# A change to a kernel

A Trainium2 kernel in raw Bass. Each change is traced through the code before it is run; then its result is given, and at the end why.

## The inputs

From the reference program:

~~~python
kernel_name = 'mk_adaln_d1_jaxref_r8_70c74a'
_drawn_inputs = setup_inputs
def setup_inputs(seed: int=0):
    np.random.seed(seed)
    _w = jnp.asarray
    def _L0_attn_setup():
        import math
        import jax, jax.numpy as jnp
        import numpy as np
        HEADS = 16
        key = jax.random.key(seed)
        k1, k2, k3, k4, k5 = jax.random.split(key, 5)
        B, S, D = (2, 256, 128)
        return {'x': jax.random.normal(k1, (B, S, D), dtype=jnp.float32), 'Wqkv': jax.random.normal(k2, (3 * D, D), dtype=jnp.float32) * (1.0 / math.sqrt(D)), 'bqkv': jax.random.normal(k3, (3 * D,), dtype=jnp.float32) * 0.02, 'Wo': jax.random.normal(k4, (D, D), dtype=jnp.float32) * (1.0 / math.sqrt(D)), 'bo': jax.random.normal(k5, (D,), dtype=jnp.float32) * 0.02}
    _L0_attn_in = _L0_attn_setup()
    def _L0_ffn_setup():
        import jax, jax.numpy as jnp
        import numpy as np
        K_TOP = 2
        key = jax.random.key(seed)
        k1, k2, k3 = jax.random.split(key, 3)
        B, S, H, E = (4, 256, 128, 8)
        hidden_states = jax.random.normal(k1, (B, S, H), dtype=jnp.float32)
        router_w = jax.random.normal(k2, (E, H), dtype=jnp.float32) * 0.02
        expert_weights = jax.random.normal(k3, (E, H, H), dtype=jnp.float32) * 0.02
        return {'hidden_states': hidden_states, 'router_w': router_w, 'expert_weights': expert_weights}
    _L0_ffn_in = _L0_ffn_setup()
    _L0_c = _w((lambda *s: np.random.randn(*s).astype(np.float32) * 0.05)(4, 128))
    _L0_wmod = _w((lambda *s: np.random.randn(*s).astype(np.float32) * 0.05)(128, 6 * 128) * 128 ** (-0.5))
    _d = {'L0_attn_x': _L0_attn_in['x'], 'L0_attn_Wqkv': _L0_attn_in['Wqkv'], 'L0_attn_bqkv': _L0_attn_in['bqkv'], 'L0_attn_Wo': _L0_attn_in['Wo'], 'L0_attn_bo': _L0_attn_in['bo'], 'L0_ffn_router_w': _L0_ffn_in['router_w'], 'L0_ffn_expert_weights': _L0_ffn_in['expert_weights'], 'L0_c': _L0_c, 'L0_wmod': _L0_wmod}
    _x0 = _d['L0_attn_x']
    _d['L0_attn_x'] = jax.random.normal(jax.random.fold_in(jax.random.key(seed), 1), (4, 1024, 128), dtype=_x0.dtype)
    del _x0
    return _d
def setup_inputs(seed=0):
    import zlib
    import numpy as np
    out = dict(_drawn_inputs(seed))
    spreads = {}
    factors = {'L0_attn_bqkv': 26.499, 'L0_attn_bo': 8.0}
    for name, (base, spread) in spreads.items():
        noise = np.random.default_rng([zlib.crc32(name.encode()), seed]).standard_normal(out[name].shape)
        drawn = base * np.exp(spread * noise) if base else spread * noise
        out[name] = jnp.asarray(drawn.astype(out[name].dtype))
    for name, factor in factors.items():
        out[name] = (out[name] * factor).astype(out[name].dtype)
    return out
~~~

## The kernel

This version passes the check below. Parts that the changes do not touch are left out, as marked.

~~~python
from contextlib import ExitStack
import concourse.bass as bass
from concourse import mybir
ALU = mybir.AluOpType
ACT = mybir.ActivationFunctionType
AX = mybir.AxisListType
F32 = mybir.dt.float32
F32R = mybir.dt.float32r
U32 = mybir.dt.uint32
I32 = mybir.dt.int32
P = 128
HEADS = 16
PARTS = 3
EPS = 1e-5
TOP_EPS = 1e-6
GATE_MIN = 0.25
NORM2_MAX = 214.0
VALUE_SCALE = 2.0 ** -16
SETUP_CT, SETUP_SILU, SETUP_WQKV, SETUP_MOD, SETUP_COLUMNS, SETUP_GATES, SETUP_ALL = 1, 4, 5, 6, 10, 11, 12
def reached(eng, sem, count):
    if not isinstance(count, int) or count > 0:
        eng.wait_ge(sem, count)
# ... lines 23 to 27 left out
def spread(ap, axis, n):
    ap = ap.unsqueeze(axis)
    shape = list(ap.shape)
    shape[axis] = n
    return ap.broadcast_to(shape)
def adaln_block(nc, x, Wqkv, bqkv, Wo, bo, router_w, expert_w, c, wmod, out):
    B, S, D = x.shape
    hd = D // HEADS
    J = HEADS
    R = S // HEADS
    G = P // R
    T = B * S // P
    TB = S // P
    NE = router_w.shape[0]
    TOK = R * J
    KT = TOK // P
    HALF = TOK // 2
# ... lines 45 to 48 left out
    PIECES = ((0, 2), (2, 4), (4, 6), (6, 8))
    assert D == P and hd == 8 and G == 2 and HALF == 512 and T % 2 == 0 and T > 8
    x_tiles = x.rearrange("b s d -> (b s) d").rearrange("(t p) d -> p t d", p=P)
    out_tiles = out.rearrange("b s d -> (b s) d").rearrange("(t p) d -> t p d", p=P)
# ... lines 53 to 55 left out
    with ExitStack() as ctx:
        def sb(name, shape, dt=F32):
            return ctx.enter_context(nc.sbuf_tensor(name, shape, dt))
        def sem(name):
            return ctx.enter_context(nc.semaphore(name))
        x_all = sb("x_all", [P, T, D])
        out_all = sb("out_all", [P, T, D])
        ident = sb("ident", [P, P])
# ... lines 64 to 86 left out
        gates = sb("gates", [P, B, D])
# ... lines 88 to 91 left out
        expert_ids = sb("expert_ids", [P, NE])
# ... lines 93 to 123 left out
        x_gated = sb("x_gated", [P, D])
        x1 = sb("x1", [P, 2, D])
        stats2 = sb("stats2", [P, 6])
        moments2 = sb("moments2", [P, 2])
# ... lines 128 to 134 stand in the diff
        router_sum = sb("router_sum", [P, 1])
        router_inv = sb("router_inv", [P, 1])
        router_p = sb("router_p", [P, NE])
        top_p = sb("top_p", [P, 8])
        top_id = sb("top_id", [P, 8], U32)
        top_idf = sb("top_idf", [P, 8])
# ... lines 141 to 143 left out
        pair_w = sb("pair_w", [P, 2])
        pair_pw = sb("pair_pw", [P, 2])
        bias_w = sb("bias_w", [P, 1])
        coef0 = sb("coef0", [P, NE])
        coef1 = sb("coef1", [P, NE])
        coef = sb("coef", [P, NE])
        weighted = sb("weighted", [P, 2, NE, D])
# ... lines 151 to 157 stand in the diff
        ps_scores = ctx.enter_context(nc.psum_tensor("ps_scores", [P, SLOTS, TOK], F32))
        ps_attn = ctx.enter_context(nc.psum_tensor("ps_attn", [P, 512], F32))
        ps_side = ctx.enter_context(nc.psum_tensor("ps_side", [P, 512], F32))
# ... lines 161 to 164 left out
        out_stored = sem("out_stored")
# ... lines 166 to 171 left out
        names = """
            stats1_done moments1_done var1_done rstd1_done xhat_done xhatT_done hT_done qk_ps_done v_ps_done
            qkT_done qk_hi_done qk_parts_done values_done
            squares_done norms_done norm_max_done normT_done norm_top_done bounded_done
            attn_saved sums_inv_done valsT_done attn_proj_done x_gated_done x1_done
            stats2_done moments2_done var2_done rstd2_done x1hat_done x1hatT_done h2T_done logits_done
# ... lines 178 to 184 stand in the diff
        probs_ready = [[sem(f"probs_ready_{k}_{g}") for g in range(G)] for k in range(KT)]
        pv_done = [sem(f"pv_done_{k}") for k in range(KT)]
        experts_done = [sem(f"experts_done_{n}") for n in range(4)]
        weighted_done = [sem(f"weighted_done_{n}") for n in range(4)]
        M_PE, M_DVE = G * KT + 1, G * KT + 3 + 2 * G
# ... lines 190 to 204 left out
            return t * n if isinstance(t, int) else eng.to_reg(t * n)
        def batch_of(eng, t):
            return t // TB if isinstance(t, int) else eng.snap(t // TB, min_val=0, max_val=B - 1)
# ... lines 208 to 220 stand in the diff
            reached(eng, q_loaded, loaded_before)
            rows = qk_parts[:, 0].bitcast(F32).rearrange("p a (g r) -> p a g r", g=G)
            for copy, a in enumerate((0, 1, 0)):
                if copy in copies:
                    eng.dma_start(q_scr[:, copy].rearrange("g d h i r -> (d h i) g r"), rows[:, a]).then_inc(q_written, 16)
        def read_q(eng, n1, parity, stacks=range(4)):
# ... lines 227 to 237 left out
        def store(eng, y1, y):
            reached(eng, ev["out_done"], y1)
            src = out_all[:, y, :] if isinstance(y, int) else out_all[:, bass.ds(y, 1), :]
            dst = out_tiles[y] if isinstance(y, int) else out_tiles[bass.ds(y, 1)]
            if isinstance(y, int):
                eng.dma_start(dst, src).then_inc(out_stored, 16)
            else:
                eng.dma_start(dst.rearrange("t p d -> p t d"), src).then_inc(out_stored, 16)
        def write_attn(eng, w1, rows):
            loaded_before = times(eng, plus(eng, w1, -1), 32)
            reached(eng, ev["attn_saved"], w1)
            reached(eng, a_loaded, loaded_before)
            for n in rows:
                g, h, q = n // 2, n % 2, 32 * n
                eng.dma_start(a_scr[8 * h:8 * h + 8, :, g, :].rearrange("j m r -> m j r"), attn[q:q + hd + 1]).then_inc(a_written, 16)
        block = ctx.enter_context(nc.Block())
        @block.sync
        def _(sp):
# ... lines 256 to 275 left out
            def read_k(n1, parity):
# ... lines 277 to 279 left out
                for g in range(G):
                    rows = k_scr[g].rearrange("a (d j) r -> (a d) (j r)", d=hd)
                    for h in range(2):
                        p0 = 64 * g + 32 * h
                        sp.dma_start(key_stack[p0:p0 + 32, parity].bitcast(F32).rearrange("p j r -> p (j r)"),
                                     spread(rows, 1, 2)).then_inc(k_loaded, 16)
            def prologue():
# ... lines 287 to 290 left out
                sp.dma_start(experts_in[:], expert_w.rearrange("e h o -> h e o")).then_inc(experts_loaded, 16)
# ... lines 292 to 295 left out
            def read_attn(w1):
                vals_before = times(sp, plus(sp, w1, -1), 1)
                written = times(sp, w1, 64)
                reached(sp, a_written, written)
                reached(sp, ev["valsT_done"], vals_before)
                rows = a_scr.rearrange("j m g r -> j m (g r)")
# ... lines 302 to 307 stand in the diff
                    n1 = plus(sp, t, 3)
                    write_k(n1)
                    write_q(sp, n1)
                    read_k(n1, parity)
                    read_q(sp, n1, parity)
# ... lines 313 to 320 stand in the diff
            g = nc.gpsimd
            g.memset(ident[:], 0.0).then_inc(ident0, 1)
            pool.wait_ge(ident0, 1)
            g.affine_select(out=ident[:], in_=ident[:], compare_op=ALU.not_equal, fill=1.0, base=0,
# ... lines 325 to 330 left out
            def rstd(u1, stats, var_eps, out_, done_in, done_var, done_out):
                reached_apart(pool, ev[done_in], u1, x_rest, 16)
                g.tensor_scalar(var_eps[:], stats[:, 1:2], EPS, 1.0, ALU.add, ALU.mult).then_inc(ev[done_var], 1)
                reached(pool, ev[done_var], u1)
                g.tensor_tensor(out_[:], var_eps[:], minus_half[:], ALU.pow).then_inc(ev[done_out], 1)
            def squares_of_tile(u1):
                reached(pool, ev["qkT_done"], u1)
                flat, src = squares[:].rearrange("p c t -> p (c t)"), qkT[:].rearrange("p c t -> p (c t)")
                g.tensor_tensor(flat, src, src, ALU.mult).then_inc(ev["squares_done"], 1)
# ... lines 340 to 344 left out
            def gated_x(y, y1):
# ... lines 346 to 348 left out
                dst = x_gated[:] if isinstance(y, int) else x_gated[:].rearrange("p (a d) -> p a d", a=1)
# ... lines 350 to 353 left out
            def router_tail(y1):
                reached_apart(pool, ev["pair_w_done"], y1, x_rest, 16)
                g.tensor_scalar(coef0[:], expert_ids[:], top_idf[:, 0:1], pair_w[:, 0:1], ALU.is_equal, ALU.mult)\
                    .then_inc(ev["coef0_done"], 1)
                g.tensor_scalar(coef1[:], expert_ids[:], top_idf[:, 1:2], pair_w[:, 1:2], ALU.is_equal, ALU.mult)\
                    .then_inc(ev["coef1_done"], 1)
            def router_coef(y1):
                weighted_before = times(pool, plus(pool, y1, -1), 1)
                reached(pool, ev["coef0_done"], y1)
                reached(pool, ev["coef1_done"], y1)
                reached(pool, weighted_done[3], weighted_before)
                g.tensor_tensor(coef[:], coef0[:], coef1[:], ALU.add).then_inc(ev["coef_done"], 1)
            def mix_eight(y1, ring):
                reached(pool, weighted_done[2], y1)
                reached(pool, weighted_done[3], y1)
                g.tensor_tensor(mix4[:], weighted[:, ring, 0:4, :], weighted[:, ring, 4:8, :], ALU.add).then_inc(ev["mix4_done"], 1)
                reached(pool, ev["mix4_done"], y1)
                g.tensor_tensor(mix2[:], mix4[:, 0:2, :], mix4[:, 2:4, :], ALU.add).then_inc(ev["mix2_done"], 1)
            def mix_two(y, y1, ring):
                reached(pool, ev["mix2_done"], y1)
                g.tensor_tensor(mixed[:], mix2[:, 0, :], mix2[:, 1, :], ALU.add).then_inc(ev["mixed_done"], 1)
                reached(pool, ev["mixed_done"], y1)
                reached(pool, ev["base_done"], y1)
                if isinstance(y, int):
                    g.tensor_tensor(out_all[:, y, :], base[:, ring, :], mixed[:], ALU.add).then_inc(ev["out_done"], 1)
                else:
                    g.tensor_tensor(out_all[:, bass.ds(y, 1), :], base[:, ring:ring + 1, :],
                                    mixed[:].rearrange("p (a d) -> p a d", a=1), ALU.add).then_inc(ev["out_done"], 1)
# ... lines 382 to 401 left out
            rstd(1, moments1, var_eps1, rstd1, "moments1_done", "var1_done", "rstd1_done")
            reached(pool, ev["qk_parts_done"], 1)
            squares_of_tile(1)
            for n1 in (2, 3):
# ... lines 406 to 418 stand in the diff
            nc.scalar.activation(c_exp[:], cT[:], ACT.Exp, scale=-1.0).then_inc(setup_act, 1)
            def router(y1):
                reached(act, ev["logits0_done"], y1)
                nc.scalar.activation(router_exp[:], logits0[:], ACT.Exp).then_inc(ev["router_exp_done"], 1)
            def tile(t, parity, before, after):
                t1 = plus(act, t, 1)
                for k in range(KT):
                    for g in range(G):
                        reached(act, scores_ready[k][g], t1)
# ... lines 428 to 436 stand in the diff
                if before == 4:
# ... lines 438 to 456 stand in the diff
                nc.scalar.activation(attn[:, 0:4].rearrange("p j r -> p (j r)"), ps_attn[:, 0:4 * R], ACT.Copy)\
# ... lines 458 to 481 stand in the diff
                for _ in range(n):
                    nc.tensor.matmul(dst, ident[:], ident[:], start=True, stop=True)
            def modulation(chunk):
                return nc.tensor.matmul(ps_attn[:, chunk * B:(chunk + 1) * B], wmod_in[:, chunk * D:(chunk + 1) * D],
                                        siluT[:], start=True, stop=True)
            def setup_first():
# ... lines 488 to 490 left out
                nc.tensor.transpose(ps_attn[:, 0:B], c_in[:], ident[0:B, 0:B]).then_inc(setup_pe, 1)
                keep_warm(3)
                pe.wait_ge(w_loaded, 16)
                for k in range(3):
                    mm = nc.tensor.transpose(ps_scores[:, 2, k * P:(k + 1) * P], wqkv_in[:, k, :], ident[:])
                mm.then_inc(setup_pe, 1)
# ... lines 497 to 509 left out
            def setup_gates(k):
                pe.wait_ge(setup_dve, SETUP_COLUMNS)
                for b in range(B):
                    mm = nc.tensor.matmul(ps_side[:, b * D:(b + 1) * D], gate_cols[:, k * B + b:k * B + b + 1].broadcast_to([P, P]),
# ... lines 514 to 518 left out
            def a_project_qk(n1, ring):
                reached(pe, ev["hT_done"], n1)
                for c in range(2):
                    mm = nc.tensor.matmul(ps_side[:, c * P:(c + 1) * P], wqkT[:, c, :], hT[:, ring, :], start=True, stop=True)
                mm.then_inc(ev["qk_ps_done"], 1)
            def a_project_v(ps, u1, ring):
                for n in range(G):
                    for odd in range(2):
                        mm = nc.tensor.matmul(ps[odd * R:(odd + 1) * R, n * R:(n + 1) * R],
# ... lines 528 to 530 left out
            def a_norms(ps, n1):
                reached(pe, ev["squares_done"], n1)
                for n in range(2):
                    mm = nc.tensor.matmul(ps[:, n * J:(n + 1) * J], squares[:, n, :], head_sum[:], start=True, stop=True)
# ... lines 535 to 591 left out
            def c_project(ps, y1, b):
                reached_apart(pe, ev["valsT_done"], y1, setup_dve, SETUP_ALL)
                rhs = wo_gated[:, b, :] if isinstance(b, int) else wo_gated[:, bass.ds(b, 1), :].rearrange("p a d -> p (a d)")
                nc.tensor.matmul(ps[:, 0:P], valsT[:], rhs, start=True, stop=True).then_inc(ev["attn_proj_done"], 1)
            def c_transpose(ps, y1):
                reached(pe, ev["x1hat_done"], y1)
                nc.tensor.transpose(ps[:, 0:P], x1hat[:], ident[:]).then_inc(ev["x1hatT_done"], 1)
            def c_logits(ps, y1, ring):
                reached(pe, ev["h2T_done"], y1)
                nc.tensor.matmul(ps[:, P:P + NE], h2T[:, ring, :], routerT[:], start=True, stop=True)\
                    .then_inc(ev["logits_done"], 1)
            def c_experts(ps, y, b, ring, piece):
                e0, e1 = PIECES[piece]
# ... lines 605 to 650 left out
            def side2(ps, at, batch, parity, before, after, past):
                if after >= 2:
# ... lines 653 to 658 stand in the diff
                if past < 3 <= before:
                    reached(pe, weighted_done[0], at[-2])
                elif before < 2:
                    reached(pe, ev["values_done"], at[2])
                elif after >= 2:
                    reached(pe, ev["qkT_done"], at[3])
# ... lines 665 to 676 stand in the diff
                return at, batch
            def between_sides(at, parity, before, k, exact):
# ... lines 679 to 686 left out
            def tile(t, parity, before, after):
# ... lines 688 to 704 left out
                for k in range(0, KT, 2):
# ... lines 706 to 718 left out
                    if k == 6:
                        drained2(at, before, after, 0)
                        side3(ps_side, at, batch, parity, before, after, 0)
                    with pe.If(flag == 0):
                        between_sides(at, parity, before, k + 1, True)
# ... lines 724 to 749 stand in the diff
                for g in range(G):
# ... lines 751 to 787 stand in the diff
            pe.wait_ge(setup_dve, SETUP_WQKV)
            a_project_qk(1, 0)
# ... lines 790 to 805 left out
        def _(dve):
            v = nc.vector
            def step(ins):
                step.n += 1
                ins.then_inc(setup_dve, 1)
# ... lines 811 to 820 left out
            def a_xhat(z, z1):
# ... lines 822 to 824 left out
                dst = xhat[:] if isinstance(z, int) else xhat[:].rearrange("p (a d) -> p a d", a=1)
# ... lines 826 to 881 left out
            def c_save(y1):
# ... lines 883 to 885 left out
                v.tensor_copy(attn[:].rearrange("p j r -> p (j r)"), ps_attn[:]).then_inc(ev["attn_saved"], 1)
            def c_vals(y1):
                loaded = times(dve, y1, 32)
                reached(dve, a_loaded, loaded)
                v.reciprocal(sums_inv[:], sums[:]).then_inc(ev["sums_inv_done"], 1)
                reached(dve, ev["sums_inv_done"], y1)
                v.tensor_tensor(valsT[:], attnT[:], sums_inv[:], ALU.mult).then_inc(ev["valsT_done"], 1)
            def c_x1(ps, y1, ring):
                reached(dve, ev["attn_proj_done"], y1)
                reached(dve, ev["x_gated_done"], y1)
                v.tensor_tensor(x1[:, ring, :], ps[:, 0:P], x_gated[:], ALU.add).then_inc(ev["x1_done"], 1)
                reached(dve, ev["x1_done"], y1)
                v.bn_stats(stats2[:], x1[:, ring, :]).then_inc(ev["stats2_done"], 1)
                reached_apart(dve, ev["stats2_done"], y1, x_rest, 16)
                v.bn_aggr(moments2[:], stats2[:]).then_inc(ev["moments2_done"], 1)
            def c_x1hat(y1, ring):
                reached(dve, ev["rstd2_done"], y1)
# ... lines 903 to 912 stand in the diff
                logits = ps[:, P:P + NE]
                reached_apart(dve, ev["logits_done"], y1, x_rest, 16)
                v.max(top_logits[:], logits).then_inc(ev["top_logits_done"], 1)
                reached(dve, ev["top_logits_done"], y1)
                v.tensor_scalar(logits0[:], logits, top_logits[:, 0:1], None, ALU.subtract).then_inc(ev["logits0_done"], 1)
            def c_router_top(y1):
# ... lines 919 to 921 left out
                v.tensor_reduce(router_sum[:], router_exp[:], AX.X, ALU.add).then_inc(ev["router_sum_done"], 1)
                reached(dve, ev["router_sum_done"], y1)
                v.reciprocal(router_inv[:], router_sum[:]).then_inc(ev["router_inv_done"], 1)
                reached(dve, ev["router_inv_done"], y1)
                v.tensor_scalar(router_p[:], router_exp[:], router_inv[:], None, ALU.mult).then_inc(ev["router_p_done"], 1)
# ... lines 927 to 929 left out
                v.max_index(top_id[:], top_p[:], router_p[:]).then_inc(ev["top_id_done"], 1)
                v.tensor_tensor(pair_sum[:], top_p[:, 0:1], top_p[:, 1:2], ALU.add).then_inc(ev["pair_sum_done"], 1)
                reached(dve, ev["top_id_done"], y1)
                v.tensor_copy(top_idf[:], top_id[:]).then_inc(ev["top_idf_done"], 1)
                reached(dve, ev["pair_sum_done"], y1)
                v.tensor_scalar(pair_eps[:], pair_sum[:], TOP_EPS, None, ALU.add).then_inc(ev["pair_eps_done"], 1)
            def c_router_weights(y1):
                reached(dve, ev["pair_eps_done"], y1)
                v.reciprocal(pair_inv[:], pair_eps[:]).then_inc(ev["pair_inv_done"], 1)
                reached(dve, ev["pair_inv_done"], y1)
                reached(dve, ev["top_idf_done"], y1)
                v.tensor_scalar(pair_w[:], top_p[:, 0:2], pair_inv[:], None, ALU.mult).then_inc(ev["pair_w_done"], 1)
            def c_router_base(y, y1, ring):
# ... lines 943 to 953 left out
            def c_weigh(ps, y1, ring, piece):
                e0, e1 = PIECES[piece]
# ... lines 956 to 995 left out
            def tile(banks, t, parity, before, after, past):
# ... lines 997 to 1034 left out
                    a_xhat(at[3], at[4])
                written2(at, before, after, past)
                if after >= 2:
# ... lines 1038 to 1047 stand in the diff
                if after >= 2:
# ... lines 1049 to 1062 stand in the diff
                reached(dve, ev["last_inv_done"], 1)
                v.tensor_tensor(last_rows[:], LAST_ROWS[:, :, :, 0:hd], spread(last_inv[:], 3, hd), ALU.mult)\
                    .then_inc(ev["last_rows_done"], 1)
# ... lines 1066 to 1118 stand in the diff
                return v.tensor_scalar(dst, src, float(k % 2), None, ALU.add)
            def prologue():
                a_hT(0, 1, 0)
# ... lines 1122 to 1138 left out
            def head_sums():
                dve.wait_ge(ident_ready, 1)
                v.tensor_reduce(head_rows[:], ident[:].rearrange("p (d j) -> p j d", d=hd), AX.X, ALU.add).then_inc(dve_consts, 1)
# ... lines 1142 to 1166 left out
            def value_bias():
                dve.wait_ge(bqkv_loaded, 16)
                bq = bqkv_rows[:].rearrange("p (k o c d) -> p o k c d", o=2, c=3, d=hd)
                for odd in range(2):
                    ins = v.tensor_scalar(bv[odd * R:(odd + 1) * R], bq[odd * R:(odd + 1) * R, odd, :, 2, :], VALUE_SCALE, None, ALU.mult)
# ... lines 1172 to 1212 left out
~~~

## The check

Each version is built for the chip and then run in the instruction-level simulator with its race detector on. The run must end, and the outputs must be finite and agree with the reference within bounds. A version can fail by a data race, a semaphore race, a deadlock, NaN or inf, wrong values, a read of memory that it has not written, or a refusal by the build. The simulator fills memory that was never written with NaN and refuses most reads of bytes that still belong to an earlier tile.

## Change 1, to the kernel above

~~~diff
--- before.py
+++ after.py
@@ -128,7 +128,7 @@
         var_eps2 = sb("var_eps2", [P, 1])
         rstd2 = sb("rstd2", [P, 1])
         x1hat = sb("x1hat", [P, D])
-        h2T = sb("h2T", [P, 2, P])
+        h2T = sb("h2T", [P, 4, P])
         top_logits = sb("top_logits", [P, 8])
         logits0 = sb("logits0", [P, NE])
         router_exp = sb("router_exp", [P, NE])
@@ -151,7 +151,28 @@
         mix4 = sb("mix4", [P, 4, D])
         mix2 = sb("mix2", [P, 2, D])
         mixed = sb("mixed", [P, D])
-        coef_last = sb("coef_last", [P, NE])
+        coef_tail = sb("coef_tail", [P, 3, NE])
+        tail_top = sb("tail_top", [P, 8])
+        tail_logits = sb("tail_logits", [P, 2, NE])
+        tail_ids = sb("tail_ids", [P, 8], U32)
+        tail_pair = sb("tail_pair", [P, 2, NE])
+        tail_mask = sb("tail_mask", [P, 2, NE])
+        tail_parts = sb("tail_parts", [P, 2, 2, NE])
+        tail_sums = sb("tail_sums", [P, 2])
+        tail_inv = sb("tail_inv", [P, 2, 2])
+        bias_p = sb("bias_p", [P, NE])
+        bias_pp = sb("bias_pp", [P, NE])
+        bias_4 = sb("bias_4", [P, 4])
+        bias_2 = sb("bias_2", [P, 2])
+        bias_1 = sb("bias_1", [P, 1])
+        bias_tail = sb("bias_tail", [P, 2])
+        weighted_t2 = sb("weighted_t2", [P, NE, D])
+        weighted_t1 = sb("weighted_t1", [P, 4, D])
+        gate_bias = sb("gate_bias", [P, 2, D])
+        acc_t1 = sb("acc_t1", [P, 4, D])
+        pairs_t3 = sb("pairs_t3", [P, 2, 2, D])
+        four_t3 = sb("four_t3", [P, 2, D])
+        sum_t3 = sb("sum_t3", [P, D])
         last_inv = sb("last_inv", [R, 2 * G, JH])
         last_rows = sb("last_rows", [R, 2 * G, JH, hd])
         base = sb("base", [P, 2, D])
@@ -178,7 +199,9 @@
             top_logits_done logits0_done router_exp_done router_sum_done router_inv_done router_p_done top_p_done top_id_done
             top_idf_done pair_sum_done pair_eps_done pair_inv_done pair_w_done pair_pw_done bias_w_done
             coef0_done coef1_done coef_done
-            attn_half_saved last_rowsT_done last_inv_done last_rows_done last_valsT_done experts_summed base_done mix4_done mix2_done mixed_done out_done
+            attn_half_saved last_rowsT_done last_inv_done last_rows_done last_valsT_done base_done
+            tail_router_steps tail_logits_done tail_exp_done tail_mask_done tail_inv_done tail_coef_done bias_steps
+            bias_tail_done gate_bias_done sum_t3_steps weighted_t1_done acc_t1_done sum_t2_done sum_t1_done tail_out_done mix4_done mix2_done mixed_done out_done
         """.split()
         ev = {n: sem(n) for n in names}
         scores_ready = [[sem(f"scores_ready_{k}_{g}") for g in range(G)] for k in range(KT)]
@@ -208,13 +231,12 @@
         def tail_bank(n):
             return ps_scores[:, n // 2, (n % 2) * HALF:(n % 2 + 1) * HALF]
         TAIL_BANKS = {(T - 4, 2): 0, (T - 4, 3): 1, (T - 3, 0): 2, (T - 3, 1): 3, (T - 3, 2): 0, (T - 3, 3): 1,
-                      (T - 2, 0): 2, (T - 2, 1): 3, (T - 2, 2): 0, (T - 2, 3): 1, (T - 1, 1): 2, (T - 1, 2): 3, (T - 1, 3): 0}
+                      (T - 2, 0): 4, (T - 2, 1): 5, (T - 2, 2): 2, (T - 2, 3): 3, (T - 1, 1): 1, (T - 1, 2): 0, (T - 1, 3): 4}
         LAST_ROWS = ps_scores[0:R, 2, :].rearrange("r (i n m) -> r n i m", i=JH, n=2 * G)
         def tail_piece(y, piece):
             return ps_side if (y, piece) == (T - 1, 0) else tail_bank(TAIL_BANKS[y, piece])
-        def tail_sum(y):
-            place = (y - (T - 4)) // 2
-            return tail_bank(4 + y % 2)[:, place * D:(place + 1) * D]
+        ROUTER_STEPS, BIAS_STEPS = 5, 5
+        SUM_T2, SUM_T1 = tail_bank(5)[:, 0:D], tail_bank(2)[:, 0:D]
         def write_q(eng, n1, copies=range(3)):
             loaded_before = times(eng, plus(eng, n1, -1), 64)
             reached(eng, ev["qk_parts_done"], n1)
@@ -302,6 +324,8 @@
                 sp.dma_start(sums[:], rows[:, hd:hd + 1].broadcast_to([J, hd, P])).then_inc(a_loaded, 16)
                 sp.dma_start(attnT[:], rows[:, 0:hd]).then_inc(a_loaded, 16)
             def tile(t, parity, before, after):
+                if after == 0:
+                    write_attn(sp, t, range(4))
                 if before:
                     read_attn(t)
                 if after >= 2:
@@ -313,8 +337,10 @@
             prologue()
             sp.dma_start(x_all[:, 4:T, :], x_tiles[:, 4:T, :]).then_inc(x_rest, 16)
             tiles(sp, tile)
-            for y in range(T - 4, T - 1):
-                store(sp, y + 1, y)
+            store(sp, T - 3, T - 4)
+            for n, y in enumerate(range(T - 3, T)):
+                reached(sp, ev["tail_out_done"], n + 1)
+                sp.dma_start(out_tiles[y], out_all[:, y, :]).then_inc(out_stored, 16)
             sp.wait_ge(out_stored, 16 * T)
         @block.gpsimd
         def _(pool):
@@ -406,13 +432,35 @@
                 rstd(n1, moments1, var_eps1, rstd1, "moments1_done", "var1_done", "rstd1_done")
             squares_of_tile(2)
             tiles(pool, body)
+            def coef_of_third_last():
+                reached(pool, ev["coef0_done"], T - 2)
+                reached(pool, ev["coef1_done"], T - 2)
+                g.tensor_tensor(coef_tail[:, 0, :], coef0[:], coef1[:], ALU.add).then_inc(ev["coef_done"], 1)
+            def tail_bias(r):
+                reached(pool, ev["tail_exp_done"], r + 1)
+                reached(pool, ev["tail_mask_done"], r + 1)
+                g.tensor_tensor(bias_p[:], tail_parts[:, r, 0, :], tail_mask[:, r, :], ALU.mult).then_inc(ev["bias_steps"], 1)
+                reached(pool, ev["bias_steps"], BIAS_STEPS * r + 1)
+                g.tensor_tensor(bias_pp[:], bias_p[:], tail_parts[:, r, 0, :], ALU.mult).then_inc(ev["bias_steps"], 1)
+                reached(pool, ev["bias_steps"], BIAS_STEPS * r + 2)
+                g.tensor_tensor(bias_4[:], bias_pp[:, 0:4], bias_pp[:, 4:8], ALU.add).then_inc(ev["bias_steps"], 1)
+                reached(pool, ev["bias_steps"], BIAS_STEPS * r + 3)
+                g.tensor_tensor(bias_2[:], bias_4[:, 0:2], bias_4[:, 2:4], ALU.add).then_inc(ev["bias_steps"], 1)
+                reached(pool, ev["bias_steps"], BIAS_STEPS * r + 4)
+                g.tensor_tensor(bias_1[:], bias_2[:, 0:1], bias_2[:, 1:2], ALU.add).then_inc(ev["bias_steps"], 1)
+                reached(pool, ev["bias_steps"], BIAS_STEPS * r + 5)
+                reached(pool, ev["tail_inv_done"], r + 1)
+                g.tensor_scalar(bias_tail[:, r:r + 1], bias_1[:], tail_inv[:, r, 0:1], tail_inv[:, r, 1:2], ALU.mult, ALU.mult)\
+                    .then_inc(ev["bias_tail_done"], 1)
+            rstd(T - 1, moments2, var_eps2, rstd2, "moments2_done", "var2_done", "rstd2_done")
             router_tail(T - 2)
-            rstd(T - 1, moments2, var_eps2, rstd2, "moments2_done", "var2_done", "rstd2_done")
-            router_coef(T - 2)
+            coef_of_third_last()
             gated_x(T - 1, T)
+            mix_eight(T - 3, 0)
             rstd(T, moments2, var_eps2, rstd2, "moments2_done", "var2_done", "rstd2_done")
-            router_tail(T - 1)
-            router_coef(T - 1)
+            tail_bias(0)
+            mix_two(T - 4, T - 3, 0)
+            tail_bias(1)
         @block.scalar
         def _(act):
             act.wait_ge(setup_dve, SETUP_CT)
@@ -428,9 +476,9 @@
                         reached(act, pv_done[(k - RING) % KT], t if k < RING else t1)
                         nc.scalar.activation(probs[:, k % RING, g, :], ps_scores[:, slot(k, g), :], ACT.Exp, scale=SCALE)\
                             .then_inc(probs_ready[k][g], 1)
-                        if before and 5 <= k * G + g < 9:
+                        if before and after and 5 <= k * G + g < 9:
                             write_attn(act, t, (k * G + g - 5,))
-                        if after == 0 and k == KT - 1 and g == 0:
+                        if after == 0 and k == 4 and g == 1:
                             router(t - 1)
                     if k == 0 and before >= 3:
                         router(plus(act, t, -2))
@@ -438,19 +486,28 @@
                     store(act, plus(act, t, -3), plus(act, t, -4))
             write_q(act, 1, (0, 1))
             read_q(act, 1, 0, (0, 1, 2))
-            def weigh(y, piece):
-                y1, ring, ps, (e0, e1) = y + 1, y % 2, tail_piece(y, piece), PIECES[piece]
-                factors = coef_last if y == T - 1 else coef
-                reached(act, experts_done[piece], y1)
-                reached(act, ev["coef_done"], y1)
-                if y < T - 2:
-                    reached(act, ev["mix4_done"], y1 - 2)
-                else:
-                    reached(act, ev["experts_summed"], y - (T - 3))
+            def weigh(y, piece, dst, factors, factors_done, factors_count):
+                e0, e1 = PIECES[piece]
+                reached(act, experts_done[piece], y + 1)
+                reached(act, ev[factors_done], factors_count)
                 for e in range(e0, e1):
-                    ins = nc.scalar.activation(weighted[:, ring, e, :], ps[:, 4 * P - (e1 - e) * D:4 * P - (e1 - e - 1) * D], ACT.Copy,
-                                               scale=factors[:, e:e + 1])
+                    ins = nc.scalar.activation(dst[:, e, :], tail_piece(y, piece)[:, 4 * P - (e1 - e) * D:4 * P - (e1 - e - 1) * D],
+                                               ACT.Copy, scale=factors[:, e:e + 1])
                 ins.then_inc(weighted_done[piece], 1)
+            def weigh_last(piece):
+                e0, e1 = PIECES[piece]
+                reached(act, experts_done[piece], T)
+                reached(act, ev["tail_coef_done"], 2)
+                for e in range(e0, e1):
+                    nc.scalar.activation(weighted_t1[:, e - 4, :], tail_piece(T - 1, piece)[:, 4 * P - (e1 - e) * D:4 * P - (e1 - e - 1) * D],
+                                         ACT.Copy, scale=coef_tail[:, 2, e:e + 1]).then_inc(ev["weighted_t1_done"], 1)
+            def exp_tail(r):
+                reached(act, ev["tail_logits_done"], r + 1)
+                nc.scalar.activation(tail_parts[:, r, 0, :], tail_logits[:, r, :], ACT.Exp).then_inc(ev["tail_exp_done"], 1)
+            def weigh_gates(r):
+                reached(act, ev["bias_tail_done"], r + 1)
+                nc.scalar.activation(gate_bias[:, r, :], gates[:, (T - 2 + r) // TB, :], ACT.Copy, scale=bias_tail[:, r:r + 1])\
+                    .then_inc(ev["gate_bias_done"], 1)
             def save():
                 reached(act, pv_done[KT - 1], T)
                 reached(act, a_written, 64 * (T - 1))
@@ -458,24 +515,20 @@
                     .then_inc(ev["attn_half_saved"], 1)
                 nc.scalar.activation(attn[:, 4:8].rearrange("p j r -> p (j r)"), ps_attn[:, 4 * R:8 * R], ACT.Copy)\
                     .then_inc(ev["attn_saved"], 1)
-            def store_last():
-                reached(act, ev["out_done"], T)
-                act.dma_start(out_tiles[T - 1], out_all[:, T - 1, :]).then_inc(out_stored, 16)
             tiles(act, tile)
             save()
-            weigh(T - 4, 2)
-            weigh(T - 4, 3)
-            weigh(T - 3, 0)
-            weigh(T - 3, 1)
-            weigh(T - 3, 2)
-            weigh(T - 3, 3)
-            router(T - 1)
-            router(T)
+            exp_tail(0)
+            weigh(T - 4, 2, weighted[:, 0], coef, "coef_done", T - 3)
+            weigh(T - 4, 3, weighted[:, 0], coef, "coef_done", T - 3)
             for piece in range(4):
-                weigh(T - 2, piece)
-            weigh(T - 1, 2)
-            weigh(T - 1, 3)
-            store_last()
+                weigh(T - 3, piece, weighted[:, 1], coef_tail[:, 0], "coef_done", T - 2)
+            for piece in range(4):
+                weigh(T - 2, piece, weighted_t2, coef_tail[:, 1], "tail_coef_done", 1)
+            exp_tail(1)
+            weigh_gates(0)
+            weigh_last(2)
+            weigh_last(3)
+            weigh_gates(1)
         @block.tensor
         def _(pe):
             def keep_warm(n, dst=ps_scores[:, 0, 0:P]):
@@ -653,6 +706,8 @@
                     a_project_qk(at[3], parity)
                 if before < 2:
                     a_project_v(ps_side[:, 2 * P:3 * P], at[2], 1 - parity)
+                if after == 0:
+                    c_logits(ps, at[-1], parity)
                 if past < 3 <= before:
                     c_experts(ps, at[-3], batch[3], 1 - parity, 0)
             def drained2(at, before, after, past):
@@ -665,12 +720,14 @@
             def side3(ps, at, batch, parity, before, after, past):
                 if after >= 3:
                     a_transpose(at[4])
-                if past < 2 <= before:
+                if past < 2 <= before and after:
                     c_logits(ps, at[-1], parity)
                 if after >= 2:
                     a_norms(ps[:, P + NE:P + NE + 2 * J], at[3])
                 if past < 3 <= before:
                     c_experts(ps, at[-3], batch[3], 1 - parity, 1)
+                if after == 0:
+                    c_project(ps, at[0], (T - 2) // TB)
             def counts(t, before):
                 at = {n: plus(pe, t, n) for n in range(-4, 5)}
                 batch = {n: batch_of(pe, at[-n]) for n in (2, 3, 4) if n <= before}
@@ -724,26 +781,25 @@
                     with pe.Else():
                         between_sides(at, parity, before, k + 1, False)
             def finish():
+                def experts(y, piece):
+                    c_experts(tail_piece(y, piece), y, y // TB, y % 2 if y < T - 2 else 2 + y % 2, piece)
+                def sum_t2(pieces):
+                    for piece in pieces:
+                        reached(pe, weighted_done[piece], T - 1)
+                        for e in range(*PIECES[piece]):
+                            nc.tensor.matmul(SUM_T2, ident[:], weighted_t2[:, e, :], start=(e == 0), stop=False)
+                c_transpose(ps_side[:, P:2 * P], T - 1)
                 for k in (KT - 2, KT - 1):
                     weigh(T - 1, T, 1, k)
-                def experts(y, piece):
-                    c_experts(tail_piece(y, piece), y, y // TB, y % 2, piece)
-                def sum_experts(y):
-                    for piece in range(4):
-                        reached(pe, weighted_done[piece], y + 1)
-                    for e in range(NE):
-                        mm = nc.tensor.matmul(tail_sum(y), ident[:], weighted[:, y % 2, e, :], start=(e == 0), stop=(e == NE - 1))
-                    mm.then_inc(ev["experts_summed"], 1)
-                reached(pe, weighted_done[1], T - 3)
-                c_project(ps_side, T - 1, (T - 2) // TB)
+                c_logits(ps_side[:, P:3 * P], T - 1, 2)
                 experts(T - 4, 2)
-                experts(T - 4, 3)
                 reached(pe, ev["attn_half_saved"], 1)
                 for i in range(JH):
                     if i == 4:
                         reached(pe, ev["attn_saved"], T)
                     mm = nc.tensor.transpose(ps_scores[0:R, 2, i * P:(i + 1) * P], attn[:, i, :], ident[:])
                 mm.then_inc(ev["last_rowsT_done"], 1)
+                experts(T - 4, 3)
                 experts(T - 3, 0)
                 experts(T - 3, 1)
                 reached(pe, ev["last_rows_done"], 1)
@@ -751,37 +807,35 @@
                     mm = nc.tensor.transpose(ps_attn[:, 3 * P + g * R:3 * P + (g + 1) * R],
                                              last_rows[:, 2 * g:2 * g + 2].rearrange("r h i d -> r (h i d)"), ident[0:R, 0:R])
                 mm.then_inc(ev["last_valsT_done"], 1)
-                c_transpose(ps_side[:, P:2 * P], T - 1)
-                c_project(ps_attn, T, (T - 1) // TB)
-                c_logits(ps_side[:, P:3 * P], T - 1, 0)
                 reached(pe, weighted_done[2], T - 3)
                 experts(T - 3, 2)
+                c_project(ps_attn, T, (T - 1) // TB)
                 reached(pe, weighted_done[3], T - 3)
                 experts(T - 3, 3)
-                sum_experts(T - 4)
+                experts(T - 2, 0)
+                experts(T - 2, 1)
                 reached(pe, weighted_done[0], T - 2)
-                experts(T - 2, 0)
-                keep_warm(2, tail_bank(5)[:, 2 * P:3 * P])
+                experts(T - 2, 2)
+                reached(pe, weighted_done[1], T - 2)
+                experts(T - 2, 3)
                 c_transpose(ps_attn[:, P:2 * P], T)
-                reached(pe, weighted_done[1], T - 2)
-                experts(T - 2, 1)
-                c_logits(ps_attn[:, P:3 * P], T, 1)
+                sum_t2((0,))
+                c_logits(ps_attn[:, P:3 * P], T, 3)
+                experts(T - 1, 0)
                 reached(pe, weighted_done[2], T - 2)
-                experts(T - 2, 2)
+                experts(T - 1, 2)
                 reached(pe, weighted_done[3], T - 2)
-                experts(T - 2, 3)
-                sum_experts(T - 3)
-                experts(T - 1, 0)
+                experts(T - 1, 1)
                 reached(pe, weighted_done[0], T - 1)
-                experts(T - 1, 1)
-                reached(pe, weighted_done[1], T - 1)
-                experts(T - 1, 2)
-                reached(pe, weighted_done[2], T - 1)
                 experts(T - 1, 3)
-                reached(pe, ev["out_done"], T - 3)
-                sum_experts(T - 2)
-                reached(pe, ev["out_done"], T - 2)
-                sum_experts(T - 1)
+                sum_t2((1, 2, 3))
+                reached(pe, ev["gate_bias_done"], 1)
+                nc.tensor.matmul(SUM_T2, ident[:], gate_bias[:, 0, :], start=False, stop=True).then_inc(ev["sum_t2_done"], 1)
+                for n in range(4):
+                    reached(pe, ev["weighted_t1_done"], n + 1)
+                    nc.tensor.matmul(SUM_T1, ident[:], weighted_t1[:, n, :], start=(n == 0), stop=False)
+                reached(pe, ev["gate_bias_done"], 2)
+                nc.tensor.matmul(SUM_T1, ident[:], gate_bias[:, 1, :], start=False, stop=True).then_inc(ev["sum_t1_done"], 1)
             setup_first()
             a_transpose(1)
             keep_warm(2)
@@ -903,10 +957,11 @@
                 reached(dve, ev["moments2_done"], y1)
                 v.tensor_scalar(x1hat[:], x1[:, ring, :], moments2[:, 0:1], rstd2[:], ALU.subtract, ALU.mult)\
                     .then_inc(ev["x1hat_done"], 1)
-            def c_h2T(ps, y, y1, ring):
+            def c_h2T(ps, y, y1, ring, own_ring=False):
                 experts_before = plus(dve, y1, -2)
                 reached(dve, ev["x1hatT_done"], y1)
-                reached(dve, experts_done[3], experts_before)
+                if not own_ring:
+                    reached(dve, experts_done[3], experts_before)
                 v.tensor_scalar(h2T[:, ring, :], ps[:, 0:P], mod_col(y, 3), mod_col(y, 2), ALU.mult, ALU.add)\
                     .then_inc(ev["h2T_done"], 1)
             def c_logits(ps, y1):
@@ -1038,10 +1093,14 @@
                     a_qk(at[3])
                 if before < 2:
                     a_values(ps_side[:, 2 * P:3 * P], at[2], 1 - parity)
+                if after == 0:
+                    c_logits(banks[2], at[-1])
                 if past < 3 <= before:
                     c_weigh(banks[2], at[-2], 1 - parity, 0)
                 if after >= 2:
                     a_qk_parts(at[2], at[3])
+                if after == 0:
+                    c_router_top(t - 1)
                 if after >= 0 and before:
                     c_vals(t)
                 written3(at, before, after, past)
@@ -1049,14 +1108,17 @@
                     a_norm_max(banks[3][:, P + NE:P + NE + 2 * J], at[3])
                 if after >= 3:
                     a_hT(at[3], at[4], 1 - parity)
-                if past < 2 <= before:
+                if past < 2 <= before and after:
                     c_logits(banks[3], at[-1])
+                if after == 0:
+                    c_x1(banks[3], t, 0)
                 if past < 3 <= before:
                     c_weigh(banks[3], at[-2], 1 - parity, 1)
                 if after == 0:
-                    c_router_top(t - 1)
                     c_router_weights(t - 1)
+                    c_x1hat(t, 0)
                     c_router_base(t - 2, t - 1, parity)
+                    c_h2T(banks[3][:, P:2 * P], t - 1, t, 2, own_ring=True)
             def last_values():
                 reached(dve, ev["last_rowsT_done"], 1)
                 v.reciprocal(last_inv[:], LAST_ROWS[:, :, :, hd]).then_inc(ev["last_inv_done"], 1)
@@ -1066,53 +1128,88 @@
             def last_valsT():
                 reached(dve, ev["last_valsT_done"], 1)
                 v.tensor_copy(valsT[:], ps_attn[:, 3 * P:4 * P]).then_inc(ev["valsT_done"], 1)
-            def last_coef():
-                reached(dve, ev["coef_done"], T - 1)
-                reached(dve, ev["pair_w_done"], T)
-                v.tensor_scalar(coef0[:], expert_ids[:], top_idf[:, 0:1], pair_w[:, 0:1], ALU.is_equal, ALU.mult)\
-                    .then_inc(ev["coef0_done"], 1)
-                v.tensor_scalar(coef1[:], expert_ids[:], top_idf[:, 1:2], pair_w[:, 1:2], ALU.is_equal, ALU.mult)\
-                    .then_inc(ev["coef1_done"], 1)
-                reached(dve, ev["coef0_done"], T)
-                reached(dve, ev["coef1_done"], T)
-                v.tensor_tensor(coef_last[:], coef0[:], coef1[:], ALU.add).then_inc(ev["coef_done"], 1)
-            def last_weigh(piece):
+            def tail_top_logits(ps, r):
+                reached(dve, ev["logits_done"], T - 1 + r)
+                v.max(tail_top[:], ps[:, P:P + NE]).then_inc(ev["tail_router_steps"], 1)
+                reached(dve, ev["tail_router_steps"], ROUTER_STEPS * r + 1)
+                v.tensor_scalar(tail_logits[:, r, :], ps[:, P:P + NE], tail_top[:, 0:1], None, ALU.subtract)\
+                    .then_inc(ev["tail_logits_done"], 1)
+            def tail_masks(ps, r):
+                v.max_index(tail_ids[:], tail_top[:], ps[:, P:P + NE]).then_inc(ev["tail_router_steps"], 1)
+                reached(dve, ev["tail_router_steps"], ROUTER_STEPS * r + 2)
+                v.tensor_tensor(tail_pair[:], spread(expert_ids[:], 1, 2), spread(tail_ids[:, 0:2], 2, NE), ALU.is_equal)\
+                    .then_inc(ev["tail_router_steps"], 1)
+                reached(dve, ev["tail_router_steps"], ROUTER_STEPS * r + 3)
+                v.tensor_tensor(tail_mask[:, r, :], tail_pair[:, 0, :], tail_pair[:, 1, :], ALU.add).then_inc(ev["tail_mask_done"], 1)
+            def tail_inverse(r):
+                reached(dve, ev["tail_exp_done"], r + 1)
+                reached(dve, ev["tail_mask_done"], r + 1)
+                v.scalar_tensor_tensor(out=tail_parts[:, r, 1, :], in0=tail_mask[:, r, :], scalar=TOP_EPS, in1=tail_parts[:, r, 0, :],
+                                       op0=ALU.add, op1=ALU.mult).then_inc(ev["tail_router_steps"], 1)
+                reached(dve, ev["tail_router_steps"], ROUTER_STEPS * r + 4)
+                v.tensor_reduce(tail_sums[:], tail_parts[:, r], AX.X, ALU.add).then_inc(ev["tail_router_steps"], 1)
+                reached(dve, ev["tail_router_steps"], ROUTER_STEPS * r + 5)
+                v.reciprocal(tail_inv[:, r, :], tail_sums[:]).then_inc(ev["tail_inv_done"], 1)
+            def tail_coef(r):
+                reached(dve, ev["tail_inv_done"], r + 1)
+                v.scalar_tensor_tensor(out=coef_tail[:, 1 + r, :], in0=tail_parts[:, r, 0, :], scalar=tail_inv[:, r, 1:2],
+                                       in1=tail_mask[:, r, :], op0=ALU.mult, op1=ALU.mult).then_inc(ev["tail_coef_done"], 1)
+            def pairs_of_third_last(n):
+                reached(dve, weighted_done[2 * n], T - 2)
+                reached(dve, weighted_done[2 * n + 1], T - 2)
+                v.tensor_tensor(pairs_t3[:, n], weighted[:, 1, 4 * n:4 * n + 2, :], weighted[:, 1, 4 * n + 2:4 * n + 4, :], ALU.add)\
+                    .then_inc(ev["sum_t3_steps"], 1)
+            def fours_of_third_last():
+                reached(dve, ev["sum_t3_steps"], 2)
+                v.tensor_tensor(four_t3[:], pairs_t3[:, 0], pairs_t3[:, 1], ALU.add).then_inc(ev["sum_t3_steps"], 1)
+            def sum_of_third_last():
+                reached(dve, ev["sum_t3_steps"], 3)
+                v.tensor_tensor(sum_t3[:], four_t3[:, 0, :], four_t3[:, 1, :], ALU.add).then_inc(ev["sum_t3_steps"], 1)
+            def out_of_third_last():
+                reached(dve, ev["sum_t3_steps"], 4)
+                reached(dve, ev["base_done"], T - 2)
+                v.tensor_tensor(out_all[:, T - 3, :], base[:, 1, :], sum_t3[:], ALU.add).then_inc(ev["tail_out_done"], 1)
+            def accumulate_last(piece):
                 e0, e1 = PIECES[piece]
-                reached(dve, weighted_done[piece], T - 1)
                 reached(dve, experts_done[piece], T)
-                reached(dve, ev["coef_done"], T)
-                reached(dve, ev["experts_summed"], 2)
-                v.tensor_tensor(weighted[:, 1, e0:e1, :], tail_piece(T - 1, piece)[:, 2 * P:4 * P].rearrange("p (e d) -> p e d", d=D),
-                                spread(coef_last[:, e0:e1], 2, D), ALU.mult).then_inc(weighted_done[piece], 1)
-            def add_experts(y):
-                reached(dve, ev["out_done"], y)
-                reached(dve, ev["experts_summed"], y - (T - 5))
-                reached(dve, ev["base_done"], y + 1)
-                v.tensor_tensor(out_all[:, y, :], base[:, y % 2, :], tail_sum(y), ALU.add).then_inc(ev["out_done"], 1)
+                reached(dve, ev["tail_coef_done"], 2)
+                for e in range(e0, e1):
+                    if e:
+                        reached(dve, ev["acc_t1_done"], e)
+                    v.scalar_tensor_tensor(out=acc_t1[:, e, :], in0=tail_piece(T - 1, piece)[:, 4 * P - (e1 - e) * D:4 * P - (e1 - e - 1) * D],
+                                           scalar=coef_tail[:, 2, e:e + 1], in1=acc_t1[:, e - 1, :] if e else x1[:, 1, :],
+                                           op0=ALU.mult, op1=ALU.add).then_inc(ev["acc_t1_done"], 1)
+            def out_of_second_last():
+                reached(dve, ev["sum_t2_done"], 1)
+                v.tensor_tensor(out_all[:, T - 2, :], x1[:, 0, :], SUM_T2, ALU.add).then_inc(ev["tail_out_done"], 1)
+            def out_of_last():
+                reached(dve, ev["acc_t1_done"], 4)
+                reached(dve, ev["sum_t1_done"], 1)
+                v.tensor_tensor(out_all[:, T - 1, :], acc_t1[:, 3, :], SUM_T1, ALU.add).then_inc(ev["tail_out_done"], 1)
             def last():
-                c_x1(ps_side, T - 1, 0)
+                side, own = ps_side[:, P:3 * P], ps_attn[:, P:3 * P]
+                tail_top_logits(side, 0)
+                tail_masks(side, 0)
                 last_values()
-                c_x1hat(T - 1, 0)
+                tail_inverse(0)
                 last_valsT()
-                c_h2T(ps_side[:, P:2 * P], T - 2, T - 1, 0)
+                tail_coef(0)
                 c_x1(ps_attn, T, 1)
-                c_logits(ps_side[:, P:3 * P], T - 1)
+                pairs_of_third_last(0)
+                pairs_of_third_last(1)
                 c_x1hat(T, 1)
-                c_router_top(T - 1)
-                c_h2T(ps_attn[:, P:2 * P], T - 1, T, 1)
-                c_router_weights(T - 1)
-                c_logits(ps_attn[:, P:3 * P], T)
-                add_experts(T - 4)
-                c_router_base(T - 2, T - 1, 0)
-                c_router_top(T)
-                c_router_weights(T)
-                last_coef()
-                add_experts(T - 3)
-                for piece in range(2):
-                    last_weigh(piece)
-                c_router_base(T - 1, T, 1)
-                add_experts(T - 2)
-                add_experts(T - 1)
+                fours_of_third_last()
+                c_h2T(own, T - 1, T, 3, own_ring=True)
+                sum_of_third_last()
+                tail_top_logits(own, 1)
+                tail_masks(own, 1)
+                tail_inverse(1)
+                tail_coef(1)
+                accumulate_last(0)
+                accumulate_last(1)
+                out_of_third_last()
+                out_of_second_last()
+                out_of_last()
             def save_modulation(k, chunk):
                 dst = mod_tab[:].rearrange("p (b i) k -> p b i k", i=TB)[:, :, :, k]
                 src = spread(ps_attn[:, chunk * B:(chunk + 1) * B], 2, TB)
~~~

### Trace

1. Inventory, hunk by hunk.
 - h2T grows from 2 to 4 rings.
 - coef_last is replaced by coef_tail and about twenty tail buffers.
 - New semaphores replace experts_summed.
 - TAIL_BANKS is remapped; SUM_T2 is bank 5 cols 0:128 and SUM_T1 is bank 2 cols 0:128.
 - SP: write_attn in the last tile, and the last three stores.
 - Pool: coef_of_third_last, tail_bias, new order.
 - ACT: write_attn dropped in the last tile, router moved to k=4 g=1, weigh rewritten, weigh_last, exp_tail, weigh_gates.
 - PE: side2 takes logits and side3 takes c_project in the last tile; finish is rewritten.
 - DVE: own_ring in c_h2T, last tile reordered, last() rewritten.

2. Sizes. T = 4·1024/128 = 32, TB = 8, R = 64, KT = 8. The last tile is t = 31, parity 1. The new buffers add roughly 15 KiB per partition; the total cannot be formed.

3. Does write_attn on SP still order its data? It waits `attn_saved` ≥ 31 and `a_loaded` ≥ 32·30, then adds 4·16 to a_written, reaching 64·31. read_attn(31) waits 64·31 on the same queue. ACT's save() waits 64·(T-1) = 1984 before overwriting attn. Closed.

4. Can the earlier router(30) deadlock? ACT stops after exp (4,1) for logits0_done 30, which needs PE's side2 logits. The PE loop lines around side2 are left out. With finish holding weigh 6 and 7, a lag of two is suggested, so side2 would need no exp past (4,1). Nothing printed shows a cycle.

5. Last-tile chain. DVE runs c_logits, c_weigh 0, c_router_top(30), c_vals(31). PE's `c_project(ps, at[0], ...)` waits valsT_done 31, DVE's c_x1 waits attn_proj_done 31, and Pool's rstd(31) now stands before router_tail(30). DVE issues c_x1 before c_router_weights, so both Pool waits are met in order. c_transpose waits x1hat_done 31, then c_h2T writes ring 2. No cycle.

6. h2T rings. experts() uses `y % 2 if y < T - 2 else 2 + y % 2`: y=28→0, 29→1, 30→2, 31→3. The c_logits calls use rings 1, 2, 3. Rings 2 and 3 are written once, so dropping the experts_done wait loses nothing.

7. The removed wait `mix4_done` in weigh: could ACT overwrite weighted[:,1] while Pool still sums y=27? ACT waits coef_done 30. Pool issues that add after the body's sums, and mix_eight itself waits mix4_done before mix2. For y=28, experts_done[2] follows x1hat_done 31, which follows Pool's rstd(31), also after the body. Covered.

8. Router arithmetic. ROUTER_STEPS counts max, max_index, is_equal, scalar_tensor_tensor and reduce: five. BIAS_STEPS also counts five. tail_sums holds S = Σe and Σ(mask+ε)e, so coef = e·mask/(Σmask·e + εS), equal to p/(p0+p1+ε). The bias is Σe²·mask times both inverses, which matches. tail_parts halves are written by ACT and DVE before the reduce (tail_exp_done, step 4).

9. Operand legality. scalar_tensor_tensor in accumulate_last takes one PSUM tensor and one SBUF tensor. Pool's new operands are all SBUF. ACT scales are [P,1] columns.

10. Tail order. DVE's pairs_of_third_last waits for ACT's four pieces of y=29, and PE issues those before c_transpose(T). Pool's mix_eight(29) needs weighted_done[2] and [3] ≥ 29, earlier still. tail_bias(0), weigh_gates(0) and sum_t2_done follow without a loop. Stores wait tail_out_done 1, 2, 3 in DVE's order 29, 30, 31.

11. PSUM bank reuse, one at a time.
 - (28,2) bank 0 and (28,3) bank 1; (29,0) and (29,1) banks 2 and 3; (29,2) waits weighted_done[2] ≥ 29; (29,3) likewise on [3].
 - (30,0) bank 4 and (30,1) bank 5 come after last_rows_done, so LAST_ROWS is free.
 - (30,2) bank 2 waits weighted_done[0] ≥ 30; (30,3) bank 3 waits [1] ≥ 30.
 - (31,2) bank 0 waits [2] ≥ 30, (31,1) bank 1 waits [3] ≥ 30, (31,3) bank 4 waits [0] ≥ 31.
 - SUM_T1 in bank 2 follows weighted_done[2] ≥ 31, so ACT has left bank 2.

12. SUM_T2 in bank 5: who else is in bank 5? (30,1) was put there by `(T - 2, 1): 5`, and ACT's weigh(T-2, 1) reads its cols 256:512. PE's `sum_t2((0,))` runs `reached(pe, weighted_done[piece], T - 1)` only for piece 0, then two matmuls into bank 5 cols 0:128. Its neighbours are c_transpose(T), waiting x1hat_done 32, and before it weighted_done[1] ≥ 30, which is piece 1 of y=29, not of y=30.

13. Does anything imply that ACT has finished weigh(30,1)? weighted_done[0] = 31 fires at the end of ACT's piece 0, and ACT's next instructions are precisely the bank 5 reads. x1hat_done 32 depends on y=29's pieces only. The wait on weighted_done[1] ≥ 31 comes later, in sum_t2((1, 2, 3)). PE's writes and ACT's reads are therefore unordered, and likely simultaneous: the signal releasing PE is what ACT passes as it begins piece 1.

14. The columns differ, so no bytes collide. The Trainium skill (PSUM page) states that a TensorE write with a ScalarE read in one bank × quadrant raises PSUM_COLLISION, even at disjoint columns, and that PSUM must be guarded by bank. The removed code kept that rule: it waited `out_done` T-3 before summing y=30 into other columns of bank 4.

15. Remaining PSUM. ps_attn: c_project follows valsT_done, the transpose follows x1hat, the logits follow h2T. ps_side: experts(31,0) follows h2T_done 32, past DVE's reads for r=0. Bank 5 gets no later start flag, so the accumulation values would be right.

16. Weighing. The values, counts and waits hold elsewhere in the printed lines. The one fault is the unordered bank 5 pair, sum_t2((0,)) against weigh(T-2, 1). The forecast is a PSUM bank conflict; the doubt is whether the detector treats disjoint columns of a bank as conflicting.

Verdict before the run: it fails with a data race (chance of passing: 39 in 100).

### Result

The version failed with a data race.

~~~text
PsumBankConflict: PSUM bank conflict (core 0): PE WRITE(ps_scores) and the earlier Activation READ(ps_scores) both use PSUM bank 5, partitions 0-31, and nothing orders them: the earlier instruction is Activation instruction #715 and engine PE is only synchronized with Activation instructions through #713.
Prior Instruction I-1410 : ACT Activation out=[dt.float32@weighted_t2_set+384:[[1024, 128], [1, 128]]] in=[dt.float32@ps_scores_set+2944:[[3072, 128], [1, 128]], 0, dt.float32@coef_tail_set+11:[[24, 128], [1, 1]], 0] func=ActivationFunctionType.Copy  update:S[weighted_done_1]++1
Current Instruction I-5067 :  PE Matmult wait:S[weighted_done_0]>=31 out=[dt.float32@ps_scores_set+2560:[[3072, 128], [1, 128]]] in=[dt.float32@weighted_t2_set:[[1024, 128], [1, 128]], dt.float32@ident_set:[[128, 128], [1, 128]]] start_tensor_calc=True stop_tensor_calc=False tile_size=(128, 128) tile_position=(0, 0) 
~~~

## Trying a fix

Steps 12 to 14 found this. The message's Activation #715 is the second read of weigh(T-2, 1), at column 2944; PE writes at 2560, both in bank 5. Waiting for weighted_done_0 reaches only #713. weighted_done_1, which #715 itself updates, must reach T - 1 = 31 before sum_t2((0,)).

~~~diff
--- before.py
+++ after.py
@@ -820,4 +820,5 @@
                 experts(T - 2, 3)
                 c_transpose(ps_attn[:, P:2 * P], T)
+                reached(pe, weighted_done[1], T - 1)
                 sum_t2((0,))
                 c_logits(ps_attn[:, P:3 * P], T, 3)
~~~

The added wait covers both ACT reads of bank 5 before the first SUM_T2 matmul. It should not deadlock: experts(T-2, 1) is already issued and weigh(T-2, 1) needs only that, its piece 0 predecessor and tail_coef(0). Counts are unchanged. SUM_T1 in bank 2 already follows ACT's reads. The remaining risk is a later fault in the tail or a wrong value that the stopped run hid. Chance of passing: 85 in 100.

The patched version passed the check.

The run confirms that waiting for `weighted_done[1]` ≥ T - 1 removes the bank 5 fault, and no second fault shows; the patched version was not run on a chip. It cures the fault. In PE's queue, `c_logits(ps_attn[:, P:3 * P], T, 3)` and the experts behind it now stand after that wait, though they do not need it. The wait and `sum_t2((0,))` could instead stand just after that `c_logits` line (not run).

## Why change 1 failed

The deciding rule, that PSUM is guarded by bank × quadrant whatever the columns, comes from the message and the PSUM page. Before the change the sums lay in `tail_bank(4 + y % 2)`, while `TAIL_BANKS` kept every expert piece that it lists in banks 0 to 3. By the PSUM page a chip would be harmed if the accesses overlap: `PSUM_COLLISION` and mostly wrong data in the read (not run).

The trace in hindsight. The forecast was right. Steps 12 and 13 decided it, and step 14 supplied the rule. Step 4 leaned on a guess about left-out lines ("a lag of two is suggested"), and step 7 on a Pool body that is not fully printed. The result settles the open doubt of step 16: the detector does treat disjoint columns of one bank as a conflict. The trace named no second fault, and the patched version showed none.

To carry over. When a change lets two engines access one PSUM bank in the same 32-partition quadrant, check that a wait orders those accesses, reads included, whatever their columns. For an accumulator placed beside results, in one bank and 32-partition quadrant, that another engine reads without waiting for the accumulator's matmuls, the wait before the first matmul must cover that engine's last read there, not only the operand being summed.
